# A change to a kernel

A Trainium2 kernel in raw Bass for eight cores. Each change is traced through the code before it is run; then its result is given, and at the end why.

## The inputs

From the reference program:

~~~python
kernel_name = 'mk_seq_preln_d1_jaxref_1024_e22fb6'
def setup_inputs(seed: int = 0):
    np.random.seed(seed)
    _w = jnp.asarray
    def _L0_attn_setup():
        import jax, jax.numpy as jnp
        import numpy as np
        import math
        D_MODEL, HEADS, KQ = (1024, 16, 64)
        B, S = (4, 2048)
        key = jax.random.key(seed)
        k0, k1, k2, k3, k4 = jax.random.split(key, 5)
        scale = D_MODEL ** (-0.5)
        return {'x_BSE': jax.random.normal(k0, (B, S, D_MODEL), dtype=jnp.float32), 'w_q': jax.random.normal(k1, (D_MODEL, HEADS, KQ), dtype=jnp.float32) * scale, 'w_k': jax.random.normal(k2, (D_MODEL, HEADS, KQ), dtype=jnp.float32) * scale, 'w_v': jax.random.normal(k3, (D_MODEL, HEADS, KQ), dtype=jnp.float32) * scale, 'w_o': jax.random.normal(k4, (D_MODEL, HEADS, KQ), dtype=jnp.float32) * scale}
    _L0_attn_in = _L0_attn_setup()
    def _L0_ffn_setup():
        import jax, jax.numpy as jnp
        import numpy as np
        N_HEADS = 4
        RAILS = 64
        RAIL_W = 16
        MULT = 4
        N_EMBD = RAILS * RAIL_W
        B, T = (4, 2048)
        key = jax.random.key(seed)
        k1, k2, k3, k4 = jax.random.split(key, 4)
        x = jax.random.normal(k1, (B, T, N_EMBD), dtype=jnp.float32)
        rail_maker = jax.random.normal(k2, (N_HEADS, RAILS, RAIL_W, RAIL_W), dtype=jnp.float32) * 0.02
        rail_up_proj = jax.random.normal(k3, (N_HEADS, RAILS, RAIL_W * MULT, RAIL_W), dtype=jnp.float32) * 0.02
        w_cproj = jax.random.normal(k4, (N_EMBD, N_EMBD * MULT * N_HEADS), dtype=jnp.float32) * 0.02
        return {'x': x, 'rail_maker': rail_maker, 'rail_up_proj': rail_up_proj, 'w_cproj': w_cproj}
    _L0_ffn_in = _L0_ffn_setup()
    _d = {
        "L0_attn_x_BSE": _L0_attn_in["x_BSE"],
        "L0_attn_w_q": _L0_attn_in["w_q"],
        "L0_attn_w_k": _L0_attn_in["w_k"],
        "L0_attn_w_v": _L0_attn_in["w_v"],
        "L0_attn_w_o": _L0_attn_in["w_o"],
        "L0_ffn_rail_maker": _L0_ffn_in["rail_maker"],
        "L0_ffn_rail_up_proj": _L0_ffn_in["rail_up_proj"],
        "L0_ffn_w_cproj": _L0_ffn_in["w_cproj"],
    }
    _x0 = _d["L0_attn_x_BSE"]
    _d["L0_attn_x_BSE"] = jax.random.normal(jax.random.fold_in(jax.random.key(seed), 1), (16, 2048, 1024), dtype=_x0.dtype)
    del _x0
    return _d
~~~

## The kernel

This version passes the check below.

~~~python
import numpy as np
import ml_dtypes
import concourse.bass as bass
import concourse.mybir as mybir
from concourse.bass_utils import run_bass_kernel_spmd
F32 = mybir.dt.float32
BF16 = mybir.dt.bfloat16
AF = mybir.ActivationFunctionType
ALU = mybir.AluOpType
AX = mybir.AxisListType
S = 2048
E = 1024
NCH = 8
NPAIR = 8
MSHIFT = 60.0
STEPS = [(b, kt) for b in range(4) for kt in range(4 * b + 4)]
NST = len(STEPS)
NIT = NPAIR * NST
DIAG = [i for i, (b, kt) in enumerate(STEPS) if kt >= 4 * b]
BLOCK_END = {i: b for i, (b, kt) in enumerate(STEPS) if kt == 4 * b + 3}
NU = 64
SB = 16512
O_X = 0
O_R = (65536, 98304)
O_SL = (131072, 147456)
O_P = 163840
O_DN = 172032
O_W = 180224
O_STG = 188416
O_XC = 196608
O_MEAN = 204800
O_RS = 206848
O_CONST = 208896
UNIT_MM = {"K": 8, "Q": 8, "V": 32, "NK": 1, "NQ": 1, "BC": 2, "RL": 16, "M": 8, "E": 8, "O": 8}
UNIT_COST = {"K": 4, "Q": 4, "V": 1.3, "NK": 4, "NQ": 4, "BC": 1, "RL": 1, "M": 4, "E": 4, "O": 4}
def pair_units(s, p):
    names = ["K0", "Q0", "K1", "Q1", "NK0", "NQ0", "V0", "K2", "Q2", "NK1", "NQ1", "V1",
             "K3", "Q3", "NK2", "NQ2", "V2", "NK3", "NQ3", "V3"]
    return [(nm[:-1], s, p, int(nm[-1])) for nm in names] + [("BC", s, p, 0)]
def plan(s):
    if s == 0:
        before = []
        names = ["M0", "E0", "M1", "E1", "K0", "Q0", "V0", "M2", "E2", "K1", "Q1", "NK0", "NQ0", "V1",
                 "M3", "E3", "K2", "Q2", "NK1", "NQ1", "V2", "K3", "Q3", "NK2", "NQ2", "NK3", "NQ3", "V3"]
        for nm in names:
            before.append((nm[:-1], s, 0, int(nm[-1])))
        before.append(("BC", s, 0, 0))
    else:
        before = pair_units(s, 0)
    by_step = []
    for p in range(NPAIR - 1):
        us = pair_units(s, p + 1)
        if s == 0 and p == 0:
            us = us + [("RL", 0, 0, i) for i in range(8)]
        items = [(u, j) for u in us for j in range(UNIT_MM[u[0]])]
        total = sum(UNIT_COST[u[0]] for u, j in items)
        width = [512 - 128 * max(0, kt - 4 * b) for b, kt in STEPS]
        chunks = [[] for _ in STEPS]
        done, t, upto = 0.0, 0, width[0] / sum(width)
        for u, j in items:
            while done / total >= upto and t < NST - 1:
                t += 1
                upto += width[t] / sum(width)
            chunks[t].append((u, j))
            done += UNIT_COST[u[0]]
        by_step += chunks
    own = [[] for _ in STEPS]
    for i in range(64):
        own[12 + i * 12 // 64].append((("O", s, 0, i // 8), i % 8))
        own[24 + i * 8 // 64].append((("O", s, 1, i // 8), i % 8))
    for i in range(32):
        own[32 + i * 8 // 32].append((("O", s, 2, i // 8), i % 8))
    own[35] += [(("M", s, 1, 0), j) for j in range(8)]
    own[38] += [(("E", s, 1, 0), j) for j in range(8)]
    by_step += own
    behind = [("O", s, 2, ec) for ec in range(4, 8)] + [("O", s, 3, ec) for ec in range(4)]
    behind += [("M", s, 1, 1)] + [("O", s, 3, ec) for ec in range(4, 8)] + [("E", s, 1, 1)]
    return before, by_step, behind
PLAN = [plan(0), plan(1)]
UID = {}
for _s in range(2):
    _b, _st, _h = PLAN[_s]
    for _u in _b:
        UID[_u] = len(UID)
    for _c in _st:
        for _u, _j in _c:
            if _j == 0:
                UID[_u] = len(UID)
    for _u in _h:
        UID[_u] = len(UID)
NF = len(UID)
def ln_index(s, second, sp):
    return 4 * (2 * s + second) + sp
FF_NORMS = [
    {0: (0, 1, 2), 1: (0, 1, 3), 6: (1, 0, 0), 12: (1, 0, 1), 18: (1, 0, 2), 24: (1, 0, 3)},
    {0: (1, 1, 2), 1: (1, 1, 3)},
]
LN_ORDER = [(s, second, sp) for s in range(2) for second in range(2) for sp in range(4)]
LI = {}
for _s in range(2):
    for _k in sorted(FF_NORMS[_s]):
        LI[FF_NORMS[_s][_k]] = len(LI)
def build_program():
    nc = bass.Bass("TRN2", target_bir_lowering=False)
    xt = nc.dram_tensor("xt", [2, E, S], F32, kind="ExternalInput").ap()
    wqkv = nc.dram_tensor("wqkv", [NPAIR, 3, 128, 1024], F32, kind="ExternalInput").ap()
    wo = nc.dram_tensor("wo", [128, 8192], F32, kind="ExternalInput").ap()
    wcp = nc.dram_tensor("wcp", [16, 128, 8192], F32, kind="ExternalInput").ap()
    mkT = nc.dram_tensor("mkT", [128, 1024], F32, kind="ExternalInput").ap()
    upT = nc.dram_tensor("upT", [128, 4096], F32, kind="ExternalInput").ap()
    y = nc.dram_tensor("y", [2, E, S], F32, kind="ExternalOutput").ap()
    wcpb = nc.dram_tensor("wcpb", [16, 128, 8192], BF16, kind="Internal").ap()
    wob = nc.dram_tensor("wob", [128, 8192], BF16, kind="Internal").ap()
    railsd = nc.dram_tensor("railsd", [128, 4096], BF16, kind="Internal").ap()
    mask_np = np.zeros((128, 2, 128), dtype=ml_dtypes.bfloat16)
    for k in range(128):
        mask_np[k, :, k:] = 1.0
    onesm_np = np.full((128, 128), 1.0 / 1024.0, dtype=ml_dtypes.bfloat16)
    ind_np = np.zeros((128, 2), dtype=ml_dtypes.bfloat16)
    ind_np[0:64, 0] = 1.0
    ind_np[64:128, 1] = 1.0
    sel_np = np.zeros((2, 256), dtype=np.float32)
    sel_np[0, 0:128] = 1.0
    sel_np[1, 128:256] = 1.0
    h_mask = nc.inline_tensor(mask_np.reshape(128, 256), name="c_mask")
    h_onesm = nc.inline_tensor(onesm_np, name="c_onesm")
    h_ind = nc.inline_tensor(ind_np, name="c_ind")
    h_sel = nc.inline_tensor(sel_np, name="c_sel")
    def sb(name, shape, dt, off):
        return nc.alloc_sbuf_tensor_at(name, shape, dt, offset=SB + off)
    xbuf = sb("xbuf", [128, 16384], F32, O_X)
    lnt = [sb("ln1_0", [128, 16384], BF16, O_R[0]), sb("ln1_1", [128, 16384], BF16, O_R[1])]
    avt = [sb("avt_0", [128, 16384], BF16, O_R[1]), sb("avt_1", [128, 16384], BF16, O_R[0])]
    ln2 = [sb("ln2_0", [128, 16384], BF16, O_R[0]), sb("ln2_1", [128, 16384], BF16, O_R[1])]
    mkb = sb("mkb", [128, 1024], BF16, O_R[1] + 12288)
    upb = sb("upb", [128, 4096], BF16, O_R[1] + 14336)
    railt = sb("railt", [128, 4096], BF16, O_R[1] + 22528)
    qs = [sb("qs%d" % i, [128, 2048], BF16, O_SL[i]) for i in range(2)]
    ks = [sb("ks%d" % i, [128, 2048], BF16, O_SL[i] + 4096) for i in range(2)]
    vs = [sb("vs%d" % i, [128, 4096], BF16, O_SL[i] + 8192) for i in range(2)]
    wot = [sb("wot%d" % i, [128, 8192], BF16, O_SL[i]) for i in range(2)]
    wff = [sb("wff%d" % i, [128, 8192], BF16, O_SL[i]) for i in range(2)]
    pt = [sb("pt%d" % i, [128, 1024], BF16, O_P + 2048 * i) for i in range(4)]
    dt_ = [sb("dt%d" % i, [128, 512], F32, O_DN + 4096 * i) for i in range(2)]
    nt = [sb("nt%d" % i, [128, 512], F32, O_DN + 4096 * i + 2048) for i in range(2)]
    hT = [sb("hT0", [128, 4096], BF16, O_P), sb("hT1", [128, 4096], BF16, O_DN)]
    wk = sb("wk", [128, 1024], BF16, O_W)
    wq = sb("wq", [128, 1024], BF16, O_W + 2048)
    wv = sb("wv", [128, 1024], BF16, O_W + 4096)
    sq = [sb("sq%d" % i, [128, 512], BF16, O_W + 6144 + 1024 * i) for i in range(2)]
    rails = sb("rails", [128, 4096], BF16, O_W)
    stg = [sb("stg%d" % i, [128, 512], F32, O_STG + 2048 * i) for i in range(4)]
    xc = sb("xc", [128, 4096], BF16, O_XC)
    mean = sb("mean", [128, 512], F32, O_MEAN)
    rs = sb("rs", [128, 512], F32, O_RS)
    mask2 = sb("mask2", [128, 256], BF16, O_CONST)
    onesm = sb("onesm", [128, 128], BF16, O_CONST + 512)
    ind = sb("ind", [128, 2], BF16, O_CONST + 768)
    crow = sb("crow", [128, 4], F32, O_CONST + 800)
    bias = [sb("bias%d" % i, [128, 8], F32, O_CONST + 832 + 32 * i) for i in range(2)]
    nmx = sb("nmx", [2, 8], F32, O_CONST + 896)
    kmx = sb("kmx", [2, 1], F32, O_CONST + 928)
    pr = sb("pr", [2, 4], F32, O_CONST + 960)
    lpr = sb("lpr", [2, 4], F32, O_CONST + 992)
    bd = sb("bd", [2, 4], F32, O_CONST + 1024)
    sel = sb("sel", [2, 256], F32, O_CONST + 1056)
    psS = nc.alloc_psum_tensor("psS", [128, 2048], F32)
    psA = nc.alloc_psum_tensor("psA", [128, 1024], F32)
    psF = nc.alloc_psum_tensor("psF", [128, 1024], F32)
    def fbank(uid):
        return psF[:, 512 * (uid % 2):512 * (uid % 2) + 512]
    def cbank(n):
        b = n % 3
        return psF[:, 0:512] if b == 2 else psA[:, 512 * b:512 * b + 512]
    lbank = psF[:, 512:1024]
    from contextlib import ExitStack
    stack = ExitStack()
    def sem(name):
        return stack.enter_context(nc.semaphore(name))
    consts_in = sem("consts_in")
    crow_set = sem("crow_set")
    ones_set = sem("ones_set")
    mkup_in = sem("mkup_in")
    rail_st = sem("rail_st")
    rail_ld = sem("rail_ld")
    wob_st = sem("wob_st")
    wo_in = sem("wo_in")
    wcp_st = [sem("wcp_st%d" % i) for i in range(4)]
    w_in = {"K": sem("wk_in"), "Q": sem("wq_in"), "V": sem("wv_in")}
    wff_in = [sem("wff_in0"), sem("wff_in1")]
    x_in = [sem("x_in%d" % i) for i in range(4)]
    st_in = [sem("st_in%d" % i) for i in range(4)]
    y_out = [sem("y_out%d" % i) for i in range(4)]
    f_mm = sem("f_mm")
    f_out = [sem("f_out0"), sem("f_out1")]
    sq_ev = sem("sq_ev")
    km_ev = sem("km_ev")
    pr_ev = sem("pr_ev")
    lpr_ev = sem("lpr_ev")
    bd_ev = sem("bd_ev")
    sc_mm = sem("sc_mm")
    p_exp = sem("p_exp")
    p_mask = sem("p_mask")
    av_blk = sem("av_blk")
    d_cp = sem("d_cp")
    n_cp = sem("n_cp")
    d_rc = sem("d_rc")
    avt_ev = sem("avt_ev")
    ln_cast = sem("ln_cast")
    ln_sq = sem("ln_sq")
    l_mm = sem("l_mm")
    l_mean = sem("l_mean")
    l_var = sem("l_var")
    ln_log = sem("ln_log")
    ln_rs = sem("ln_rs")
    ln_sub = sem("ln_sub")
    ln_done = sem("ln_done")
    r_mm = sem("r_mm")
    gelu = sem("gelu")
    c_mm = sem("c_mm")
    c_add = sem("c_add")
    def slot(s, p):
        return (s + p) % 2
    def wff_of(s, g):
        return wff[(slot(s, 7) + g) % 2]
    def ends(chunk):
        return [u for u, j in chunk if j == UNIT_MM[u[0]] - 1]
    def ln_src(key, c):
        s, second, sp = key
        if s == 1 and not second:
            return stg[c % 4][:]
        return xbuf[:, c * 2048 + sp * 512:c * 2048 + sp * 512 + 512]
    def ln_dst(key, c):
        s, second, sp = key
        t = ln2[s] if second else lnt[s]
        return t[:, c * 2048 + sp * 512:c * 2048 + sp * 512 + 512]
    def diag_index(T):
        return (T // NST) * len(DIAG) + DIAG.index(T % NST)
    def width(it):
        b, kt = STEPS[it % NST]
        return 512 - 128 * max(0, kt - 4 * b)
    def block_index(s, it):
        if 0 <= it < NIT and it % NST in BLOCK_END:
            return (s * NPAIR + it // NST) * 4 + BLOCK_END[it % NST]
        return None
    def wait_unit_out(eng, u):
        eng.wait_ge(f_out[UID[u] % 2], UID[u] // 2 + 1)
    def wait_unit_mm(eng, u):
        eng.wait_ge(f_mm, UID[u] + 1)
    def wait_mean_mm(eng, key):
        if ("M",) + key in UID:
            wait_unit_mm(eng, ("M",) + key)
        else:
            eng.wait_ge(l_mm, 2 * LI[key] + 1)
    def wait_square_mm(eng, key):
        if ("E",) + key in UID:
            wait_unit_mm(eng, ("E",) + key)
        else:
            eng.wait_ge(l_mm, 2 * LI[key] + 2)
    def wait_var(eng, key):
        if ("E",) + key in UID:
            wait_unit_out(eng, ("E",) + key)
        else:
            eng.wait_ge(l_var, LI[key] + 1)
    def tensor(pe):
        def unit(u, j):
            kind, s, p, i = u
            uid = UID[u]
            ps = fbank(uid)
            n = s * NPAIR + p
            end = j == UNIT_MM[kind] - 1
            if j == 0:
                if uid >= 2:
                    pe.wait_ge(f_out[uid % 2], uid // 2)
                if kind in ("K", "Q", "V"):
                    if i == 0:
                        pe.wait_ge(w_in[kind], 16 * (n + 1))
                    if p == 0 and kind == "K":
                        pe.wait_ge(ln_done, 8 * ln_index(s, 0, i) + 8)
            if kind in ("K", "Q"):
                w = wk if kind == "K" else wq
                mm = pe.matmul(ps, w[:, 128 * j:128 * j + 128],
                               lnt[s][:, j * 2048 + i * 512:j * 2048 + i * 512 + 512],
                               start=(j == 0), stop=end)
            elif kind == "V":
                tt, c = divmod(j, 8)
                tok = c * 2048 + i * 512 + tt * 128
                mm = pe.matmul(ps[:, 128 * tt:128 * tt + 128], lnt[s][:, tok:tok + 128],
                               wv[:, 128 * c:128 * c + 128], start=(c == 0), stop=(c == 7))
            elif kind in ("NK", "NQ"):
                nn = n * 8 + 2 * i + (kind == "NQ")
                pe.wait_ge(sq_ev, nn + 1)
                mm = pe.matmul(ps[0:2, :], ind[:], sq[nn % 2][:], start=True, stop=True)
            elif kind == "BC":
                if j == 0:
                    pe.wait_ge(bd_ev, n + 1)
                mm = pe.matmul(ps[:, 4 * j:4 * j + 4], sel[:, 128 * j:128 * j + 128], bd[:, 0:4],
                               start=True, stop=True)
            elif kind == "RL":
                if i == 0 and j == 0:
                    pe.wait_ge(mkup_in, 32)
                g, t = divmod(j, 4)
                G = 4 * i + g
                mm = pe.matmul(ps[32 * t:32 * t + 32, 128 * g:128 * g + 128],
                               mkb[32 * t:32 * t + 32, 32 * G:32 * G + 32],
                               upb[32 * t:32 * t + 32, 128 * G:128 * G + 128],
                               start=True, stop=True, tile_position=(32 * t, 32 * t))
            elif kind == "O":
                if i == 0 and j == 0:
                    pe.wait_ge(wo_in, 16 * (s + 1))
                    pe.wait_ge(avt_ev, (s * NPAIR + 7) * 4 + p + 1)
                mm = pe.matmul(ps, wot[1 - slot(s, 7)][:, 1024 * j + 128 * i:1024 * j + 128 * i + 128],
                               avt[s][:, j * 2048 + p * 512:j * 2048 + p * 512 + 512],
                               start=(j == 0), stop=end)
            else:
                k = ln_index(s, p, i)
                if kind == "M":
                    pe.wait_ge(ln_cast, 8 * k + j + 1)
                else:
                    pe.wait_ge(ln_sq, 8 * k + j + 1)
                mm = pe.matmul(ps, onesm[:], xc[:, 512 * j:512 * j + 512], start=(j == 0), stop=end)
            if end:
                mm.then_inc(f_mm, 1)
        def scores(s, it):
            p, t = divmod(it, NST)
            b, kt = STEPS[t]
            T = s * NIT + it
            w = width(it)
            sl = slot(s, p)
            if t == 0:
                wait_unit_out(pe, ("K", s, p, 3))
                wait_unit_out(pe, ("Q", s, p, 3))
            if it >= 2:
                pe.wait_ge(p_exp, T - 1)
            elif it == 0 and s == 1:
                pe.wait_ge(gelu, 2 * NU)
            for hh in range(2):
                mm = pe.matmul(
                    psS[:, (T % 2) * 1024 + 512 * hh + 512 - w:(T % 2) * 1024 + 512 * hh + 512],
                    ks[sl][64 * hh:64 * hh + 64, 128 * kt:128 * kt + 128],
                    qs[sl][64 * hh:64 * hh + 64, 512 * b + 512 - w:512 * b + 512],
                    start=True, stop=True)
            mm.then_inc(sc_mm, 1)
        def values(s, it):
            p, t = divmod(it, NST)
            b, kt = STEPS[t]
            T = s * NIT + it
            w = width(it)
            bi = (s * NPAIR + p) * 4 + b
            sl = slot(s, p)
            if t == 0:
                wait_unit_out(pe, ("V", s, p, 3))
                wait_unit_out(pe, ("V", s, p, 2))
                if it == 0:
                    pe.wait_ge(ones_set, 2 * (s + 1))
            if kt == 0 and bi > 0:
                pe.wait_ge(d_cp, bi)
                pe.wait_ge(n_cp, bi)
            if kt >= 4 * b:
                pe.wait_ge(p_mask, diag_index(T) + 1)
            elif it >= NIT - 2:
                pe.wait_ge(p_exp, T + 1)
            for hh in range(2):
                mm = pe.matmul(
                    psA[:, 512 * hh + 512 - w:512 * hh + 512],
                    vs[sl][:, 256 * kt + 128 * hh:256 * kt + 128 * hh + 128],
                    pt[T % 4][:, 512 * hh + 512 - w:512 * hh + 512],
                    start=(kt == 0), stop=(kt == 4 * b + 3))
            if kt == 4 * b + 3:
                mm.then_inc(av_blk, 1)
        def rail(s, u, h):
            g, tt = divmod(u, 4)
            G = 2 * g + h
            c = G % 8
            qn = (s * NU + u) * 2 + h
            if qn > s * 2 * NU:
                pe.wait_ge(gelu, qn)
            else:
                pe.wait_ge(p_exp, (s + 1) * NIT)
                pe.wait_ge(rail_ld, 16 * (s + 1))
            if g < 4:
                pe.wait_ge(ln_done, 8 * ln_index(s, 1, tt) + c + 1)
            for t in range(4):
                mm = pe.matmul(psS[:, 512 * t:512 * t + 512],
                               rails[32 * t:32 * t + 32, 128 * G:128 * G + 128],
                               ln2[s][32 * t:32 * t + 32, c * 2048 + tt * 512:c * 2048 + tt * 512 + 512],
                               start=True, stop=True, tile_position=(32 * t, 0))
            mm.then_inc(r_mm, 1)
        def norm_sum(key, square):
            k = ln_index(*key)
            if square:
                pe.wait_ge(l_mean, LI[key] + 1)
            elif LI[key] > 0:
                pe.wait_ge(l_var, LI[key])
            for c in range(NCH):
                pe.wait_ge(ln_sq if square else ln_cast, 8 * k + c + 1)
                mm = pe.matmul(lbank, onesm[:], xc[:, 512 * c:512 * c + 512],
                               start=(c == 0), stop=(c == 7))
            mm.then_inc(l_mm, 1)
        pe.wait_ge(consts_in, 64)
        for s in range(2):
            before, by_step, behind = PLAN[s]
            if s == 1:
                pe.wait_ge(c_add, NU * NCH)
                pe.wait_ge(l_var, 6)
            for u in before:
                for j in range(UNIT_MM[u[0]]):
                    unit(u, j)
            for it in range(NIT + 2):
                if it < NIT:
                    scores(s, it)
                    for u, j in by_step[it]:
                        unit(u, j)
                if it >= 2:
                    values(s, it - 2)
            for u in behind:
                for j in range(UNIT_MM[u[0]]):
                    unit(u, j)
            rail(s, 0, 0)
            rail(s, 0, 1)
            pe.wait_ge(d_cp, (s + 1) * NPAIR * 4)
            pe.wait_ge(n_cp, (s + 1) * NPAIR * 4)
            wait_unit_out(pe, behind[-1])
            wait_unit_out(pe, behind[-2])
            for u in range(NU):
                g, tt = divmod(u, 4)
                if tt == 0:
                    pe.wait_ge(wff_in[(slot(s, 7) + g) % 2], 16 * (8 * s + g // 2 + 1))
                for ec in range(NCH):
                    if ec == 2 and u - 1 in FF_NORMS[s]:
                        norm_sum(FF_NORMS[s][u - 1], True)
                    if ec == 4 and u + 1 < NU:
                        rail(s, u + 1, 0)
                    if ec == 6 and u + 1 < NU:
                        rail(s, u + 1, 1)
                    if ec == 7 and u in FF_NORMS[s]:
                        norm_sum(FF_NORMS[s][u], False)
                    n = (s * NU + u) * NCH + ec
                    if n >= 3:
                        pe.wait_ge(c_add, n - 2)
                    for f in range(8):
                        if ec == 0 and f % 4 == 0:
                            pe.wait_ge(gelu, 2 * (s * NU + u) + 1 + f // 4)
                        mm = pe.matmul(cbank(n),
                                       wff_of(s, g)[:, 1024 * ec + 128 * f:1024 * ec + 128 * f + 128],
                                       hT[u % 2][:, 512 * f:512 * f + 512],
                                       start=(f == 0), stop=(f == 7))
                    mm.then_inc(c_mm, 1)
    def scalar(act):
        def cast(key, c):
            s, second, sp = key
            k = ln_index(*key)
            if c == 0:
                if k > 0:
                    wait_square_mm(act, LN_ORDER[k - 1])
                if second:
                    wait_unit_out(act, ("O", s, sp, 7))
                    wait_unit_out(act, ("O", s, sp, 6))
                elif s == 0:
                    act.wait_ge(x_in[sp], 32)
            if s == 1 and not second:
                m = 16 * sp + c
                act.wait_ge(st_in[m % 4], 16 * (m // 4 + 1))
            act.copy(xc[:, 512 * c:512 * c + 512], ln_src(key, c)).then_inc(ln_cast, 1)
        def mean_out(key, ps, out):
            k = ln_index(*key)
            wait_mean_mm(act, key)
            if k > 0:
                act.wait_ge(ln_done, 8 * k)
            act.copy(mean[:], ps)
            act.activation(rs[:], ps, AF.Square).then_inc(out, 1)
        def rstd(key):
            k = ln_index(*key)
            wait_var(act, key)
            act.activation(rs[:], rs[:], AF.Ln, bias=crow[:, 0:1]).then_inc(ln_log, 1)
            act.wait_ge(ln_log, k + 1)
            act.activation(rs[:], rs[:], AF.Exp, scale=-0.5).then_inc(ln_rs, 1)
        def unit(u):
            kind, s, p, i = u
            uid = UID[u]
            if kind == "K":
                wait_unit_mm(act, u)
                act.copy(ks[slot(s, p)][:, 512 * i:512 * i + 512], fbank(uid)).then_inc(f_out[uid % 2], 1)
            elif kind == "M":
                mean_out((s, p, i), fbank(uid), f_out[uid % 2])
        def bound(s, p):
            n = s * NPAIR + p
            act.wait_ge(pr_ev, n + 1)
            act.activation(lpr[:], pr[:], AF.Ln).then_inc(lpr_ev, 1)
            act.wait_ge(lpr_ev, n + 1)
            act.activation(bd[:], lpr[:], AF.Exp, scale=0.5).then_inc(bd_ev, 1)
        def exps(s, it):
            p, t = divmod(it, NST)
            b, kt = STEPS[t]
            T = s * NIT + it
            w = width(it)
            n = s * NPAIR + p
            if t == 0:
                wait_unit_out(act, ("BC", s, p, 0))
            act.wait_ge(sc_mm, T + 1)
            for hh in range(2):
                ex = act.activation(
                    pt[T % 4][:, 512 * hh + 512 - w:512 * hh + 512],
                    psS[:, (T % 2) * 1024 + 512 * hh + 512 - w:(T % 2) * 1024 + 512 * hh + 512],
                    AF.Exp, bias=bias[n % 2][:, 4 * hh + b:4 * hh + b + 1], scale=0.125)
            ex.then_inc(p_exp, 1)
        def den_out(bi):
            act.wait_ge(av_blk, bi + 1)
            if bi >= 2:
                act.wait_ge(avt_ev, bi - 1)
            act.copy(dt_[bi % 2][0:64, :], psA[64:128, 0:512])
            act.copy(dt_[bi % 2][64:128, :], psA[0:64, 512:1024]).then_inc(d_cp, 1)
        def gelus(s, u, h):
            qn = (s * NU + u) * 2 + h
            act.wait_ge(r_mm, qn + 1)
            if u == 1 and h == 0:
                act.wait_ge(avt_ev, (s + 1) * NPAIR * 4)
            act.activation(hT[u % 2][:, 2048 * h:2048 * h + 2048], psS[:], AF.Gelu).then_inc(gelu, 1)
        act.wait_ge(crow_set, 1)
        for s in range(2):
            before, by_step, behind = PLAN[s]
            for u in before:
                if u[0] == "M":
                    for c in range(NCH):
                        cast((s, 0, u[3]), c)
                if u[0] == "BC":
                    bound(s, 0)
                unit(u)
                if u[0] == "E":
                    rstd((s, 0, u[3]))
            for it in range(NIT + 2):
                p, t = divmod(it, NST)
                if it < NIT:
                    exps(s, it)
                    if p == 7 and 26 <= t < 34:
                        cast((s, 1, 0), t - 26)
                    for u in ends(by_step[it]):
                        unit(u)
                    if p < 7 and (("V", s, p + 1, 3), 16) in by_step[it]:
                        bound(s, p + 1)
                    if p == 7 and t == 39:
                        rstd((s, 1, 0))
                bi = block_index(s, it - 2)
                if bi is not None:
                    den_out(bi)
            for c in range(NCH):
                cast((s, 1, 1), c)
            for u in behind:
                unit(u)
            rstd((s, 1, 1))
            gelus(s, 0, 0)
            gelus(s, 0, 1)
            for u in range(NU):
                if u - 1 in FF_NORMS[s]:
                    rstd(FF_NORMS[s][u - 1])
                if u in FF_NORMS[s]:
                    for c in range(NCH):
                        cast(FF_NORMS[s][u], c)
                if u + 1 < NU:
                    gelus(s, u + 1, 0)
                    gelus(s, u + 1, 1)
                if u in FF_NORMS[s]:
                    mean_out(FF_NORMS[s][u], lbank, l_mean)
    def vector(dve):
        def squares(key):
            k = ln_index(*key)
            wait_mean_mm(dve, key)
            for c in range(NCH):
                dve.tensor_mul(xc[:, 512 * c:512 * c + 512], xc[:, 512 * c:512 * c + 512],
                               xc[:, 512 * c:512 * c + 512]).then_inc(ln_sq, 1)
        def variance(key, ps, out):
            wait_square_mm(dve, key)
            if ("M",) + key in UID:
                wait_unit_out(dve, ("M",) + key)
            else:
                dve.wait_ge(l_mean, LI[key] + 1)
            dve.tensor_tensor(rs[:], ps, rs[:], ALU.subtract).then_inc(out, 1)
        def normed(key, c0, n):
            s, second, sp = key
            k = ln_index(*key)
            if c0 == 0:
                dve.wait_ge(ln_rs, k + 1)
            lag = min(2, n - 1)
            for i in range(n + lag):
                c = c0 + i
                if i < n:
                    if s == 1 and not second:
                        m = 16 * sp + 8 + c
                        dve.wait_ge(st_in[m % 4], 16 * (m // 4 + 1))
                    if 8 * k + c >= 4:
                        dve.wait_ge(ln_done, 8 * k + c - 3)
                    dve.tensor_tensor(stg[c % 4][:], ln_src(key, c), mean[:], ALU.subtract).then_inc(ln_sub, 1)
                c -= lag
                if c >= c0:
                    dve.wait_ge(ln_sub, 8 * k + c + 1)
                    dve.tensor_tensor(ln_dst(key, c), stg[c % 4][:], rs[:], ALU.mult).then_inc(ln_done, 1)
        def unit(u):
            kind, s, p, i = u
            uid = UID[u]
            ps = fbank(uid)
            out = f_out[uid % 2]
            n = s * NPAIR + p
            if kind == "Q":
                wait_unit_mm(dve, u)
                dve.tensor_copy(qs[slot(s, p)][:, 512 * i:512 * i + 512], ps).then_inc(out, 1)
            elif kind == "V":
                wait_unit_mm(dve, u)
                vv = vs[slot(s, p)][:, 1024 * i:1024 * i + 1024].rearrange("p (t c) -> p t c", c=256)
                pv = ps.rearrange("p (t c) -> p t c", c=128)
                dve.tensor_copy(vv[:, :, 0:64], pv[:, :, 0:64])
                dve.tensor_copy(vv[:, :, 192:256], pv[:, :, 64:128]).then_inc(out, 1)
            elif kind in ("NK", "NQ"):
                wait_unit_mm(dve, u)
                col = i + 4 * (kind == "NK")
                dve.reduce_max(nmx[:, col:col + 1], ps[0:2, :], axis=AX.X).then_inc(out, 1)
                if kind == "NQ" and i == 3:
                    wait_unit_out(dve, ("NK", s, p, 3))
                    wait_unit_out(dve, ("NQ", s, p, 3))
                    dve.reduce_max(kmx[:], nmx[:, 4:8], axis=AX.X).then_inc(km_ev, 1)
                    dve.wait_ge(km_ev, n + 1)
                    dve.tensor_scalar(pr[:], nmx[:, 0:4], kmx[:, 0:1], 1e-18,
                                      ALU.mult, ALU.max).then_inc(pr_ev, 1)
            elif kind == "BC":
                wait_unit_mm(dve, u)
                dve.tensor_scalar(bias[n % 2][:], ps[:, 0:8], -0.125, MSHIFT,
                                  ALU.mult, ALU.add).then_inc(out, 1)
            elif kind == "RL":
                wait_unit_mm(dve, u)
                dve.tensor_copy(railt[:, 512 * i:512 * i + 512], ps).then_inc(out, 1)
            elif kind == "O":
                wait_unit_mm(dve, u)
                if i == 0:
                    dve.wait_ge(x_in[p], 32 * (s + 1))
                xx = xbuf[:, i * 2048 + p * 512:i * 2048 + p * 512 + 512]
                dve.tensor_add(xx, xx, ps).then_inc(out, 1)
            elif kind == "M":
                squares((s, p, i))
            elif kind == "E":
                variance((s, p, i), ps, out)
        def mask(s, it):
            T = s * NIT + it
            w = width(it)
            dve.wait_ge(p_exp, T + 1)
            pv = pt[T % 4].ap().rearrange("p (h q) -> p h q", h=2)[:, :, 512 - w:640 - w]
            dve.tensor_tensor(pv, pv, mask2.ap().rearrange("p (h q) -> p h q", h=2),
                              ALU.mult).then_inc(p_mask, 1)
        def num_out(bi):
            dve.wait_ge(av_blk, bi + 1)
            if bi >= 2:
                dve.wait_ge(avt_ev, bi - 1)
            dve.tensor_copy(nt[bi % 2][0:64, :], psA[0:64, 0:512])
            dve.tensor_copy(nt[bi % 2][64:128, :], psA[64:128, 512:1024]).then_inc(n_cp, 1)
        def den_reciprocal(bi, r):
            if r == 0:
                dve.wait_ge(d_cp, bi + 1)
            dve.reciprocal(dt_[bi % 2][:, 128 * r:128 * r + 128],
                           dt_[bi % 2][:, 128 * r:128 * r + 128]).then_inc(d_rc, 1)
        dve.memset(crow[:, 0:1], 1e-5).then_inc(crow_set, 1)
        dve.wait_ge(consts_in, 64)
        for s in range(2):
            before, by_step, behind = PLAN[s]
            for u in before:
                unit(u)
                if u[0] == "E":
                    normed((s, 0, u[3]), 0, 8)
            for it in range(NIT + 2):
                if it >= 1 and (it - 1) % NST in DIAG and it - 1 < NIT:
                    mask(s, it - 1)
                if it < NIT:
                    for u in ends(by_step[it]):
                        unit(u)
                bi = block_index(s, it - 2)
                if bi is not None:
                    num_out(bi)
                for r in range(4):
                    bi = block_index(s, it - 3 - r)
                    if bi is not None:
                        den_reciprocal(bi, r)
            for j, u in enumerate(behind):
                if j < 4:
                    den_reciprocal((s + 1) * NPAIR * 4 - 1, j)
                unit(u)
                if j < 8:
                    normed((s, 1, 0), j, 1)
            for u in range(NU):
                for ec in range(NCH):
                    n = (s * NU + u) * NCH + ec
                    g, tt = divmod(u, 4)
                    xx = xbuf[:, ec * 2048 + tt * 512:ec * 2048 + tt * 512 + 512]
                    dve.wait_ge(c_mm, n + 1)
                    dve.tensor_add(xx, xx, cbank(n)).then_inc(c_add, 1)
                    if u == 0:
                        normed((s, 1, 1), ec, 1)
                    if ec == 2 and u - 1 in FF_NORMS[s]:
                        variance(FF_NORMS[s][u - 1], lbank, l_var)
                    if 3 <= ec < 7 and u - 1 in FF_NORMS[s] and FF_NORMS[s][u - 1][1] == 1:
                        normed(FF_NORMS[s][u - 1], 2 * (ec - 3), 2)
                    if u - 2 in FF_NORMS[s] and FF_NORMS[s][u - 2][1] == 0:
                        normed(FF_NORMS[s][u - 2], ec, 1)
                if u in FF_NORMS[s]:
                    squares(FF_NORMS[s][u])
    def gpsimd(gp):
        def w_load(kind, n):
            i = ("K", "Q", "V").index(kind)
            gp.dma_start((wk, wq, wv)[i][:], wqkv[n % NPAIR, i]).then_inc(w_in[kind], 16)
        def square(u):
            kind, s, p, i = u
            nn = (s * NPAIR + p) * 8 + 2 * i + (kind == "Q")
            wait_unit_out(gp, u)
            if nn >= 2:
                n2, r2 = divmod(nn - 2, 8)
                wait_unit_mm(gp, ("NQ" if r2 % 2 else "NK", n2 // NPAIR, n2 % NPAIR, r2 // 2))
            src = (ks if kind == "K" else qs)[slot(s, p)][:, 512 * i:512 * i + 512]
            gp.tensor_tensor(sq[nn % 2][:], src, src, ALU.mult).then_inc(sq_ev, 1)
        def unit(u):
            kind, s, p, i = u
            if kind in ("K", "Q"):
                square(u)
            if kind in ("K", "Q", "V") and i == 3 and p < 7:
                wait_unit_mm(gp, u)
                w_load(kind, s * NPAIR + p + 1)
        def product(s, bi):
            gp.wait_ge(d_rc, 4 * bi + 4)
            gp.wait_ge(n_cp, bi + 1)
            p, b = divmod(bi - s * NPAIR * 4, 4)
            if s == 0 and p == 3 and b == 0:
                gp.wait_ge(rail_st, 16)
            gp.tensor_tensor(avt[s][:, p * 2048 + b * 512:p * 2048 + b * 512 + 512],
                             nt[bi % 2][:], dt_[bi % 2][:], ALU.mult).then_inc(avt_ev, 1)
        for kind in ("K", "Q", "V"):
            w_load(kind, 0)
        for s in range(2):
            before, by_step, behind = PLAN[s]
            for i in range(2):
                vv = vs[i].ap().rearrange("p (t c) -> p t c", c=256)
                gp.memset(vv[:, :, 64:192], 1.0).then_inc(ones_set, 1)
            for u in before:
                unit(u)
            if s == 0:
                gp.dma_start(mkb[:], mkT).then_inc(mkup_in, 16)
                gp.dma_start(upb[:], upT).then_inc(mkup_in, 16)
            for it in range(NIT):
                p, t = divmod(it, NST)
                for u in ends(by_step[it]):
                    unit(u)
                if s == 0 and t in (6, 26):
                    i = 2 * p + (t == 26)
                    if i >= 4:
                        gp.wait_ge(wcp_st[i % 4], 16 * (i // 4))
                    gp.dma_start(wcpb[i], wcp[i]).then_inc(wcp_st[i % 4], 16)
                if s == 0 and p == 0 and t == 16:
                    gp.dma_start(wob, wo).then_inc(wob_st, 16)
                bi = block_index(s, it - 6)
                if bi is not None:
                    product(s, bi)
            product(s, (s + 1) * NPAIR * 4 - 1)
            if s == 0:
                gp.wait_ge(r_mm, 2 * NU)
                for kind in ("K", "Q", "V"):
                    w_load(kind, NPAIR)
                gp.wait_ge(c_mm, NU * NCH)
    def sync(sy):
        for dst, src in [(onesm, h_onesm), (mask2, h_mask), (ind, h_ind), (sel, h_sel)]:
            sy.dma_start(dst[:], src.ap()).then_inc(consts_in, 16)
        def x_load(s, sp):
            xv = xbuf.ap().rearrange("p (c t) -> p c t", t=2048)
            xr = xt[s].rearrange("(c p) t -> p c t", p=128)
            for h in range(2):
                sy.dma_start(xv[:, 4 * h:4 * h + 4, 512 * sp:512 * sp + 512],
                             xr[:, 4 * h:4 * h + 4, 512 * sp:512 * sp + 512]).then_inc(x_in[sp], 16)
        def stage(key, second_time, c):
            sp = key[2]
            k = ln_index(*key)
            m = 16 * sp + 8 * second_time + c
            if second_time:
                if c < 4:
                    sy.wait_ge(ln_cast, 8 * k + c + 5)
                else:
                    sy.wait_ge(ln_done, 8 * k + c - 3)
            elif c < 4:
                sy.wait_ge(ln_done, 8 * (k - 1) + c + 5)
            else:
                sy.wait_ge(ln_cast, 8 * k + c - 3)
            sy.dma_start(stg[m % 4][:], xt[1, 128 * c:128 * c + 128, 512 * sp:512 * sp + 512]
                         ).then_inc(st_in[m % 4], 16)
        def wff_load(s, g):
            sy.wait_ge(wcp_st[g % 4], 16 * (g // 4 + 1))
            sy.dma_start(wff_of(s, g)[:], wcpb[g]).then_inc(wff_in[(slot(s, 7) + g) % 2], 16)
        for sp in range(4):
            x_load(0, sp)
        for s in range(2):
            before, by_step, behind = PLAN[s]
            if s == 0:
                wait_unit_out(sy, ("RL", 0, 0, 6))
                wait_unit_out(sy, ("RL", 0, 0, 7))
                sy.dma_start(railsd, railt[:]).then_inc(rail_st, 16)
                sy.wait_ge(rail_st, 16)
            wait_unit_mm(sy, ("BC", s, 7, 0))
            sy.dma_start(rails[:], railsd).then_inc(rail_ld, 16)
            sy.wait_ge(av_blk, (s * NPAIR + 7) * 4)
            sy.wait_ge(wob_st, 16)
            sy.dma_start(wot[1 - slot(s, 7)][:], wob).then_inc(wo_in, 16)
            sy.wait_ge(av_blk, (s + 1) * NPAIR * 4)
            wff_load(s, 0)
            wait_unit_mm(sy, ("O", s, 3, 7))
            wff_load(s, 1)
            for u in range(NU):
                g, tt = divmod(u, 4)
                if tt == 0 and 1 <= g < 15:
                    sy.wait_ge(c_mm, (s * NU + u) * NCH)
                    wff_load(s, g + 1)
                if u in FF_NORMS[s] and FF_NORMS[s][u][1] == 0:
                    for c in range(8):
                        stage(FF_NORMS[s][u], 0, c)
                if u - 1 in FF_NORMS[s] and FF_NORMS[s][u - 1][1] == 0:
                    for c in range(8):
                        stage(FF_NORMS[s][u - 1], 1, c)
                if g == 15:
                    for ec in range(NCH):
                        sy.wait_ge(c_add, (s * NU + u) * NCH + ec + 1)
                        sy.dma_start(y[s, 128 * ec:128 * ec + 128, 512 * tt:512 * tt + 512],
                                     xbuf[:, ec * 2048 + tt * 512:ec * 2048 + tt * 512 + 512]
                                     ).then_inc(y_out[tt], 16)
                    if s == 0 and tt > 0:
                        sy.wait_ge(y_out[tt - 1], 128)
                        x_load(1, tt - 1)
            if s == 0:
                sy.wait_ge(y_out[3], 128)
                x_load(1, 3)
        for tt in range(4):
            sy.wait_ge(y_out[tt], 256)
    block = stack.enter_context(nc.Block())
    block.tensor(tensor)
    block.scalar(scalar)
    block.vector(vector)
    block.gpsimd(gpsimd)
    block.sync(sync)
    stack.close()
    return nc
_NC_CACHE = {}
def _get_nc():
    if "nc" not in _NC_CACHE:
        _NC_CACHE["nc"] = build_program()
    return _NC_CACHE["nc"]
def _host_layouts(w_q, w_k, w_v, w_o, rail_maker, rail_up_proj, w_cproj):
    def by_pair(w):
        w = np.asarray(w, dtype=np.float32).reshape(8, 128, 8, 128)
        return w.transpose(2, 1, 0, 3).reshape(NPAIR, 128, 1024)
    wqkv_h = np.ascontiguousarray(np.stack([by_pair(w_k), by_pair(w_q), by_pair(w_v)], axis=1))
    woT = np.asarray(w_o, dtype=np.float32).reshape(E, E).T
    wo_h = np.ascontiguousarray(woT.reshape(8, 128, 1024).transpose(1, 0, 2).reshape(128, 8192))
    wcpT = np.asarray(w_cproj, dtype=np.float32).T
    wcp_h = np.ascontiguousarray(
        wcpT.reshape(16, 8, 128, 8, 128).transpose(0, 2, 3, 1, 4).reshape(16, 128, 8192))
    mk = np.asarray(rail_maker, dtype=np.float32)
    up = np.asarray(rail_up_proj, dtype=np.float32)
    mkT_h = np.zeros((128, 1024), dtype=np.float32)
    upT_h = np.zeros((128, 4096), dtype=np.float32)
    for G in range(32):
        h4, g8 = divmod(G, 8)
        for t in range(4):
            rp = 4 * g8 + t
            r0, r1 = 2 * rp, 2 * rp + 1
            mkT_h[32 * t:32 * t + 16, 32 * G:32 * G + 16] = mk[h4, r0].T
            mkT_h[32 * t + 16:32 * t + 32, 32 * G + 16:32 * G + 32] = mk[h4, r1].T
            upT_h[32 * t:32 * t + 16, 128 * G:128 * G + 64] = up[h4, r0].T
            upT_h[32 * t + 16:32 * t + 32, 128 * G + 64:128 * G + 128] = up[h4, r1].T
    return wqkv_h, wo_h, wcp_h, mkT_h, upT_h
def kernel(L0_attn_x_BSE, L0_attn_w_q, L0_attn_w_k, L0_attn_w_v, L0_attn_w_o,
           L0_ffn_rail_maker, L0_ffn_rail_up_proj, L0_ffn_w_cproj):
    x = np.asarray(L0_attn_x_BSE, dtype=np.float32)
    xt_full = np.ascontiguousarray(x.transpose(0, 2, 1))
    wqkv_h, wo_h, wcp_h, mkT_h, upT_h = _host_layouts(
        L0_attn_w_q, L0_attn_w_k, L0_attn_w_v, L0_attn_w_o,
        L0_ffn_rail_maker, L0_ffn_rail_up_proj, L0_ffn_w_cproj)
    nc = _get_nc()
    in_maps = []
    for c in range(8):
        in_maps.append({
            "xt": np.ascontiguousarray(xt_full[2 * c:2 * c + 2]),
            "wqkv": wqkv_h, "wo": wo_h, "wcp": wcp_h, "mkT": mkT_h, "upT": upT_h,
        })
    res = run_bass_kernel_spmd(nc, in_maps, core_ids=list(range(8)))
    shards = [np.asarray(r["y"]) for r in res.results]
    out = np.concatenate(shards, axis=0)
    return np.ascontiguousarray(out.transpose(0, 2, 1)).astype(np.float32)
~~~

## The check

Each version is built for the chip and then run in the instruction-level simulator with its race detector on. The run must end, and the outputs must be finite and agree with the reference within bounds. A version can fail by a data race, a semaphore race, a deadlock, NaN or inf, wrong values, a read of memory that it has not written, or a refusal by the build. The simulator fills memory that was never written with NaN and refuses most reads of bytes that still belong to an earlier tile.

## Change 1, to the kernel above

~~~diff
--- before.py
+++ after.py
@@ -19,6 +19,10 @@
 DIAG = [i for i, (b, kt) in enumerate(STEPS) if kt >= 4 * b]
 BLOCK_END = {i: b for i, (b, kt) in enumerate(STEPS) if kt == 4 * b + 3}
 NU = 64
+UNITS = [(0, 0), (0, 1), (1, 0), (1, 1), (0, 2), (0, 3), (1, 2), (1, 3)]
+UNITS += [(g, tt) for g in range(2, 16) for tt in range(4)]
+FIRST = {g: UNITS.index((g, 0)) for g in range(16)}
+LAST = {UNITS.index((g, 3)): g for g in range(16)}
 SB = 16512
 O_X = 0
 O_R = (65536, 98304)
@@ -92,8 +96,8 @@
 def ln_index(s, second, sp):
     return 4 * (2 * s + second) + sp
 FF_NORMS = [
-    {0: (0, 1, 2), 1: (0, 1, 3), 6: (1, 0, 0), 12: (1, 0, 1), 18: (1, 0, 2), 24: (1, 0, 3)},
-    {0: (1, 1, 2), 1: (1, 1, 3)},
+    {0: (0, 1, 2), 2: (0, 1, 3), 8: (1, 0, 0), 14: (1, 0, 1), 20: (1, 0, 2), 26: (1, 0, 3)},
+    {0: (1, 1, 2), 2: (1, 1, 3)},
 ]
 LN_ORDER = [(s, second, sp) for s in range(2) for second in range(2) for sp in range(4)]
 LI = {}
@@ -369,7 +373,7 @@
             if kt == 4 * b + 3:
                 mm.then_inc(av_blk, 1)
         def rail(s, u, h):
-            g, tt = divmod(u, 4)
+            g, tt = UNITS[u]
             G = 2 * g + h
             c = G % 8
             qn = (s * NU + u) * 2 + h
@@ -414,17 +418,17 @@
                 if it >= 2:
                     values(s, it - 2)
             for u in behind:
+                if u == ("O", s, 3, 4):
+                    rail(s, 0, 0)
+                if u[0] == "E":
+                    rail(s, 0, 1)
                 for j in range(UNIT_MM[u[0]]):
                     unit(u, j)
-            rail(s, 0, 0)
-            rail(s, 0, 1)
             pe.wait_ge(d_cp, (s + 1) * NPAIR * 4)
             pe.wait_ge(n_cp, (s + 1) * NPAIR * 4)
-            wait_unit_out(pe, behind[-1])
-            wait_unit_out(pe, behind[-2])
             for u in range(NU):
-                g, tt = divmod(u, 4)
-                if tt == 0:
+                g, tt = UNITS[u]
+                if u == FIRST[g]:
                     pe.wait_ge(wff_in[(slot(s, 7) + g) % 2], 16 * (8 * s + g // 2 + 1))
                 for ec in range(NCH):
                     if ec == 2 and u - 1 in FF_NORMS[s]:
@@ -438,10 +442,13 @@
                     n = (s * NU + u) * NCH + ec
                     if n >= 3:
                         pe.wait_ge(c_add, n - 2)
+                    if u == 0 and ec == 2:
+                        wait_unit_out(pe, behind[-1])
+                        wait_unit_out(pe, behind[-2])
                     for f in range(8):
                         if ec == 0 and f % 4 == 0:
                             pe.wait_ge(gelu, 2 * (s * NU + u) + 1 + f // 4)
-                        mm = pe.matmul(cbank(n),
+                        mm = pe.matmul(cbank(u * NCH + ec),
                                        wff_of(s, g)[:, 1024 * ec + 128 * f:1024 * ec + 128 * f + 128],
                                        hT[u % 2][:, 512 * f:512 * f + 512],
                                        start=(f == 0), stop=(f == 7))
@@ -458,9 +465,6 @@
                     wait_unit_out(act, ("O", s, sp, 6))
                 elif s == 0:
                     act.wait_ge(x_in[sp], 32)
-            if s == 1 and not second:
-                m = 16 * sp + c
-                act.wait_ge(st_in[m % 4], 16 * (m // 4 + 1))
             act.copy(xc[:, 512 * c:512 * c + 512], ln_src(key, c)).then_inc(ln_cast, 1)
         def mean_out(key, ps, out):
             k = ln_index(*key)
@@ -547,13 +551,13 @@
                 cast((s, 1, 1), c)
             for u in behind:
                 unit(u)
-            rstd((s, 1, 1))
             gelus(s, 0, 0)
             gelus(s, 0, 1)
+            rstd((s, 1, 1))
             for u in range(NU):
                 if u - 1 in FF_NORMS[s]:
                     rstd(FF_NORMS[s][u - 1])
-                if u in FF_NORMS[s]:
+                if u in FF_NORMS[s] and FF_NORMS[s][u][1] == 1:
                     for c in range(NCH):
                         cast(FF_NORMS[s][u], c)
                 if u + 1 < NU:
@@ -680,15 +684,15 @@
                 if j < 4:
                     den_reciprocal((s + 1) * NPAIR * 4 - 1, j)
                 unit(u)
-                if j < 8:
-                    normed((s, 1, 0), j, 1)
+                if 4 <= j < 8:
+                    normed((s, 1, 0), 2 * j - 8, 2)
             for u in range(NU):
                 for ec in range(NCH):
                     n = (s * NU + u) * NCH + ec
-                    g, tt = divmod(u, 4)
+                    g, tt = UNITS[u]
                     xx = xbuf[:, ec * 2048 + tt * 512:ec * 2048 + tt * 512 + 512]
                     dve.wait_ge(c_mm, n + 1)
-                    dve.tensor_add(xx, xx, cbank(n)).then_inc(c_add, 1)
+                    dve.tensor_add(xx, xx, cbank(u * NCH + ec)).then_inc(c_add, 1)
                     if u == 0:
                         normed((s, 1, 1), ec, 1)
                     if ec == 2 and u - 1 in FF_NORMS[s]:
@@ -727,6 +731,13 @@
                 gp.wait_ge(rail_st, 16)
             gp.tensor_tensor(avt[s][:, p * 2048 + b * 512:p * 2048 + b * 512 + 512],
                              nt[bi % 2][:], dt_[bi % 2][:], ALU.mult).then_inc(avt_ev, 1)
+        def staged_casts(key):
+            k = ln_index(*key)
+            wait_square_mm(gp, LN_ORDER[k - 1])
+            for c in range(NCH):
+                m = 16 * key[2] + c
+                gp.wait_ge(st_in[m % 4], 16 * (m // 4 + 1))
+                gp.tensor_copy(xc[:, 512 * c:512 * c + 512], stg[c % 4][:]).then_inc(ln_cast, 1)
         for kind in ("K", "Q", "V"):
             w_load(kind, 0)
         for s in range(2):
@@ -755,6 +766,9 @@
                     product(s, bi)
             product(s, (s + 1) * NPAIR * 4 - 1)
             if s == 0:
+                for u in range(NU):
+                    if u in FF_NORMS[s] and FF_NORMS[s][u][1] == 0:
+                        staged_casts(FF_NORMS[s][u])
                 gp.wait_ge(r_mm, 2 * NU)
                 for kind in ("K", "Q", "V"):
                     w_load(kind, NPAIR)
@@ -805,10 +819,10 @@
             wait_unit_mm(sy, ("O", s, 3, 7))
             wff_load(s, 1)
             for u in range(NU):
-                g, tt = divmod(u, 4)
-                if tt == 0 and 1 <= g < 15:
+                g, tt = UNITS[u]
+                if u - 1 in LAST and LAST[u - 1] < 14:
                     sy.wait_ge(c_mm, (s * NU + u) * NCH)
-                    wff_load(s, g + 1)
+                    wff_load(s, LAST[u - 1] + 2)
                 if u in FF_NORMS[s] and FF_NORMS[s][u][1] == 0:
                     for c in range(8):
                         stage(FF_NORMS[s][u], 0, c)
~~~

### Trace

1. The hunks, in order.
 - `UNITS`, `FIRST`, `LAST`: new order of the 64 feed-forward units.
 - `FF_NORMS`: trips become 0, 2, 8, 14, 20, 26 (s=0) and 0, 2 (s=1).
 - `rail`: decodes `UNITS[u]`.
 - Tensor, `behind`: `rail(s,0,0)` moves before `("O",s,3,4)` and `rail(s,0,1)` before E (psS, `r_mm`, `gelu`). The waits for the last two units move to u=0, ec=2.
 - `cbank(n)` becomes `cbank(u*NCH+ec)` on PE and DVE (psA, psF).
 - Scalar: staged casts and their `st_in` wait leave; `rstd((s,1,1))` goes behind two gelus.
 - Vector: `normed((s,1,0))` runs in pairs at j=4..7.
 - GpSimd: `staged_casts` (xc, stg, `st_in`, `ln_cast`).
 - Sync: `wff_load` is driven by `LAST`.

2. Tables. `FIRST` is 0:0, 1:2, 2:8, then 4g. `LAST` is 5:0, 7:1, 11:2, ..., 63:15. For g>=2 the index is 4g+tt, as before. Units 60..63 are (15, 0..3), so the y stores and `x_load(1, tt-1)` keep their order.

3. Weight slots: can a load overwrite a slot still being read? At u=6, `LAST[5]`=0, so Sync waits `c_mm` for 6 units and loads g=2 into g=0's slot; units 0, 1, 4, 5 were g=0's only ones. At u=8 it loads 3 after units 2, 3, 6, 7. A middle trip, u=28, loads 8. The last, u=56, has `LAST[55]`=13 and loads 15; u=60 has 14, not below 14. PE waits `wff_in` with 16*(8s+g//2+1) at `FIRST[g]`, matching one load per slot in order. Units 4 and 5 return to g=0 without a wait, but that slot is unchanged until `c_mm` passes unit 5. Closed.

4. Early rails: is psS free and are the inputs ready? `rail(s,0,0)` waits `p_exp` for (s+1)*NIT and `rail_ld`, so every exponential has read psS and `rails` is loaded. It also needs `ln_done` 8k+1 for (s,1,0). DVE writes c=0,1 at j=4, before the PE reaches j=9. The O units at j=4..7 need no later PE work, and `rstd((s,1,0))` was issued at t=39. Closed.

5. Does `rail(s,0,1)` before E deadlock? It waits `gelu` = 128s+1. ACT first runs M's `mean_out`, which needs M's matmul (j=8, already issued) and `ln_done` 8k, meaning all of `normed((s,1,0))`; j=7 of DVE ends that. Then `gelus(s,0,0)` waits `r_mm` from the first rail. The cycle would need `rstd((s,1,1))` ahead of the gelus, since E comes after the rail. The moved line puts it behind them: `gelus(s,0,1)` needs only the second rail, and `rstd` then needs E. No cycle.

6. Does the earlier gelu overwrite pt? hT0 covers pt0..pt3. The last `values` precede the rail on PE, and the Trainium skill's TensorE page states that MATMULs start and complete in program order, so `r_mm` implies those reads ended. hT1 covers dt/nt and still waits for every `avt_ev`. Later, `rail(s,u+1,h)` at ec 4 and 6 follows unit u-1, the last reader of that hT. Closed.

7. Moved waits and banks. With the local index, ec=0 and 1 go to psA halves, and ec=2 goes to psF[0:512]. `d_cp`/`n_cp` waits precede ec=0 and guard psA. The unit waits precede ec=2's matmul, and lbank is first used at ec=7. For s=1, n=512 gives n%3=2, so the old index would have started in psF; the local index starts in psA. Reuse distance remains three and `c_add >= n-2` still covers it. At the boundary PE has waited `c_add` 512. DVE uses the same index. Closed.

8. Norm arrival versus rails. Unit 1 = (0,1) needs (s,1,1) c=0,1, written by DVE at u=0, ec=0,1, before the PE's ec=4 and ec=6 requests can be starved; c_mm for those is already out. Unit 2 = (1,0) uses (s,1,0). Unit 3 uses (s,1,1), complete after u=0. Unit 4 = (0,2) is railed at u=3; (s,1,2) is summed at u=0 ec=7, its squares are summed at u=1 ec=2 and it is normed at u=1 ec=3..6. Unit 5 = (0,3) is railed at u=4; its norm ends at u=3, ec=6. Adds into xbuf of tt=2 and tt=3 begin at u=4 and 5, after `normed` and the casts read them. Adds to tt=1 begin at u=1, after (s,1,1)'s eighth chunk. Closed.

9. `normed` in pairs: c0=0, 2, 4, 6, n=2, lag=1. Chunk c waits `ln_done` 8k+c-3; for c=c0+1 that is 8k+c0-2, already reached. Each multiply waits its `ln_sub`. All 64 chunk counts remain consecutive.

10. Staged casts, SBUF. GpSimd copies fp32 stg to bf16 xc, both in SBUF, which the engine reaches. For key (1,0,0), k=8: it waits `l_mm` >= 2*LI+2 with `LN_ORDER[7]`=(0,1,3), LI=1, so 4. PE has then finished reading xc, and DVE's in-place squares are ordered before that through `ln_sq`. Each copy waits `st_in[m%4]` = 16*(m//4+1), the wait removed from ACT. Sync refills slot c-4 only after `ln_cast` 8k+c-3; second-time loads wait `ln_cast` 8k+c+5 or `ln_done`. Closed.

11. Two engines now increment `ln_cast`: can ACT's and GpSimd's increments meet one wait? GpSimd's first comes after `l_mm` 4, which PE raised after waiting ACT's counts through 64. ACT's next cast is k=12 and waits the square sum of (1,0,3), LI=5, `l_mm` 12, after PE consumed GpSimd's counts through 96. Handoffs are ordered both ways. Within GpSimd no copy reads what another wrote, so the page's warning about its eight cores does not bite, and each core treats instructions in FIFO order.

12. Deadlock through Sync and GpSimd: Sync at u=8 loads g=3, then stages; at u=9 it stalls until DVE's u=10 norms, whose weights (g=2) came at u=6. Keys 14, 20, 26 stall until u=16, 22, 28, whose weights g=4, 5, 7 were loaded at u=12, 16, 24. The next loads 5, 7, 8 are needed at 20, 28, 32, after each stall ends. GpSimd enters casts after its last product, then waits `r_mm` 128 and reloads K/Q/V weights over `rails` as before. All casts end by u=26. No cycle.

13. ACT's remaining half of a staged norm: `mean_out` after `gelus(u+1)` waits `l_mm` and `ln_done` 8k, so mean and rs are free. `rstd` at u+1 waits `l_var` from DVE's ec=2. DVE norms at u+2. PE's next sum waits `l_var` for the old lbank. Closed.

14. Weighing: no fault was found. The riskiest new access is GpSimd's write into xc with `ln_cast` shared by two engines; `wait_square_mm(gp, LN_ORDER[k - 1])` closes it, with ACT's matching wait at k=12. The forecast is a pass.

Verdict before the run: it passes the check (chance of passing: 90 in 100).

### Result

The version passed the check. It also gave the right result on a Trainium2 chip.

## Why change 1 passed

A near version failed with a data race:

~~~text
PsumBankConflict: PSUM bank conflict (core 0): PE WRITE(psF) and the earlier DVE READ(psF) both use PSUM bank 6, partitions 0-31, and nothing orders them: the earlier instruction is DVE instruction #1926 and engine PE is only synchronized with DVE instructions through #1925.
Prior Instruction I-26370 : DVE TensorTensor out=[dt.float32@xbuf_43_set+15872:[[16384, 128], [1, 512]]] in=[dt.float32@xbuf_43_set+15872:[[16384, 128], [1, 512]], dt.float32@psF_set:[[1024, 128], [1, 512]]] op=AluOpType.add  update:S[f_out0]++1
[cut]
~~~

From that version to this one:

~~~diff
--- before.py
+++ after.py
@@ -443,5 +443,5 @@
                     if n >= 3:
                         pe.wait_ge(c_add, n - 2)
-                    if u == 0 and ec == 1:
+                    if u == 0 and ec == 2:
                         wait_unit_out(pe, behind[-1])
                         wait_unit_out(pe, behind[-2])
@@ -449,5 +449,5 @@
                         if ec == 0 and f % 4 == 0:
                             pe.wait_ge(gelu, 2 * (s * NU + u) + 1 + f // 4)
-                        mm = pe.matmul(cbank(n),
+                        mm = pe.matmul(cbank(u * NCH + ec),
                                        wff_of(s, g)[:, 1024 * ec + 128 * f:1024 * ec + 128 * f + 128],
                                        hT[u % 2][:, 512 * f:512 * f + 512],
@@ -693,5 +693,5 @@
                     xx = xbuf[:, ec * 2048 + tt * 512:ec * 2048 + tt * 512 + 512]
                     dve.wait_ge(c_mm, n + 1)
-                    dve.tensor_add(xx, xx, cbank(n)).then_inc(c_add, 1)
+                    dve.tensor_add(xx, xx, cbank(u * NCH + ec)).then_inc(c_add, 1)
                     if u == 0:
                         normed((s, 1, 1), ec, 1)
~~~

The weakest place is the start of the feed-forward loop, where the change lets the PE begin before the last `behind` units have left psF. It holds because `cbank(u * NCH + ec)` restarts in each sequence: ec=0 and 1 use the two psA halves, guarded by the `d_cp` and `n_cp` waits. The first write to psF[:, 0:512] is at ec=2, behind `wait_unit_out(pe, behind[-2])`.

In the near version the wait stood at ec == 1 and the bank came from `cbank(n)`. For s=0 bank 2 first comes at ec=2, after the wait. For s=1, n begins at 512, and 512 % 3 = 2, so ec=0 writes psF before the wait.

The message's DVE read has xbuf offset 15872 = 7·2048 + 3·512 and signals `f_out0`. That is the add of ("O", s, 3, 7), which is `behind[-2]`, in psF[:, 0:512], bank 6. The message does not print s, but only s=1 fits: at s=0 the near version's wait at ec=1 precedes the first psF write of the loop, at ec=2.

The rule comes from the message, and the PSUM page agrees: two engines on one bank and quadrant need an ordering. Before the change, both unit waits preceded the whole loop, so `cbank(n)` was safe.

The trace in hindsight. The forecast was right. Step 7 decided it: it recounted n=512 as n%3=2, saw that the old index would start s=1 in psF, and placed the unit waits before ec=2's write. Step 14 ranks the GpSimd write to xc as riskiest instead; steps 10 and 11 close that one correctly, with `l_mm` 4 and 12 and `ln_cast` 64 and 96.

No step that the forecast rests on is false. Step 9's "All 64 chunk counts" is right only for one sequence: 16 norms of 8 chunks make 128 in the whole kernel, and they too remain consecutive.

The pass settles the doubts about deadlock from the early rails and staged casts (steps 5 and 12) and about the shared `ln_cast` (step 11) in the simulator; the right result on the chip was reported separately. No step rested on left-out lines.

To carry over. When a wait is moved from before a loop to an inner trip, work out which PSUM bank each earlier trip writes in every outer pass; a rotating index that runs on across passes may begin in a different bank (here 512 % 3 = 2).
